# A change to a kernel

A Trainium2 kernel in raw Bass. Each change is traced through the code before it is run; then its result is given, and at the end why.

## The inputs

From the reference program:

~~~python
kernel_name = 'mk_conv_seq_d2_conv_nhwc128_r4_410a8e'
~~~

The reference program's inputs, by name, type and shape:

~~~text
x: float32 [1, 128, 128, 32]
L0_conv_ln1_w: float32 [32]
L0_conv_ln1_b: float32 [32]
L0_conv_left1: float32 [32, 32]
L0_conv_left2: float32 [32, 32]
L0_conv_right1: float32 [32, 32]
L0_conv_right2: float32 [32, 32]
L0_conv_ln2_w: float32 [32]
L0_conv_ln2_b: float32 [32]
L0_conv_out_w: float32 [32, 32]
L0_conv_gate: float32 [32, 32]
L1_conv_W_left: float32 [32, 32]
L1_conv_b_left: float32 [32]
L1_conv_W_right: float32 [32, 32]
L1_conv_b_right: float32 [32]
L1_conv_W_gate: float32 [32, 32]
L1_conv_b_gate: float32 [32]
L1_conv_W_eq: float32 [32, 32]
L1_conv_b_eq: float32 [32]
L1_conv_W_out: float32 [32, 32]
L1_conv_b_out: float32 [32]
L1_conv_ln_scale: float32 [32]
L1_conv_ln_bias: float32 [32]
~~~

## The kernel

This version passes the check below.

~~~python
import concourse.bass as bass
from concourse import mybir
from contextlib import ExitStack
P = 128
CH = 32
GRP = P // CH
CHUNKS = 8
SPC = P // CHUNKS
COLS = SPC * CH
BLK = COLS // P
EPS = 1e-5
MATS = ["left1", "right1", "left2", "right2", "gate0", "out0", "wleft", "weq", "wgate", "wright", "wout"]
VECS = ["ln1_w", "ln1_b", "ln2_w", "ln2_b", "b_left", "b_eq", "b_right", "b_gate", "b_out"]
ROWS = ["ln_scale", "ln_bias"]
SUMS1 = [(0, 8), (8, 16), (16, 32), (32, 48), (48, 64), (64, 96), (96, 112), (112, 128)]
ROOTS1 = [(0, 8), (8, 16), (16, 32), (32, 48), (48, 64), (64, 96), (96, 128)]
TURNS = [(0, 8), (8, 16)] + [(16 * n, 16 * n + 16) for n in range(1, 8)]
OWN_CENTRE = 1
WARM_UP = 10
SPLIT_FROM = 2
LOW_POOL = [2, 3]
LOW_DVE = [c for c in range(SPLIT_FROM, CHUNKS) if c not in LOW_POOL]
POOL_SQ = 5
FIRST2 = 3 * SPC
GATE0_BANK = [0, 1, 3, 4, 5, 6, 7, 3]
GATES_FIRST = 2
ROOTS3 = [(0, 2), (2, 4), (4, 6), (6, 7), (7, 8)]
ROOT3_AT = {5: 0, 7: 1, 9: 2}
SCALE_AT = {6: [0], 7: [1], 8: [2], 9: [3]}
BIAS_AT = {7: [0], 8: [1], 9: [2, 3]}
def holding(ranges, s):
    return next(n for n, (lo, hi) in enumerate(ranges) if lo <= s < hi)
def pair_layers(nc, x, weights, rows, out):
    fp32, fp32r = mybir.dt.float32, mybir.dt.float32r
    ALU, ACT, AX = mybir.AluOpType, mybir.ActivationFunctionType, mybir.AxisListType
    x_tok_dram = x[0].rearrange("s r c -> r s c")
    out_tok_dram = out[0].rearrange("s r c -> r s c")
    n_w = weights.shape[1]
    with ExitStack() as ctx:
        def sb(name, shape, dt=fp32):
            return ctx.enter_context(nc.sbuf_tensor(name, shape, dt))
        def sem(name):
            return ctx.enter_context(nc.semaphore(name))
        w_rep = sb("w_rep", [P, n_w])
        row_rep = sb("row_rep", [P, len(ROWS), CH])
        mask = sb("mask", [P, GRP, CH])
        ident = sb("ident", [P, P])
        centre_blk = sb("centre_blk", [P, P])
        lr_blk = sb("lr_blk", [P, GRP, 4, CH])
        lr_high = sb("lr_high", [P, GRP, 4, CH], fp32r)
        lr_low = sb("lr_low", [P, GRP, 4, CH], fp32r)
        gate0_blk = sb("gate0_blk", [P, P])
        out0_raw_blk = sb("out0_raw_blk", [P, P])
        out0_scaled = sb("out0_scaled", [P, CH])
        out0_blk = sb("out0_blk", [P, P])
        q_bias = sb("q_bias", [P, 1])
        leq = sb("leq", [P, CH])
        leq_blk = sb("leq_blk", [P, P])
        centre_scaled = sb("centre_scaled", [P, P])
        wout_scaled = sb("wout_scaled", [P, P])
        leq_bias = sb("leq_bias", [P, 1])
        gate1_bias = sb("gate1_bias", [P, 1])
        gate1_blk = sb("gate1_blk", [P, P])
        proj_high = sb("proj_high", [P, 2, P], fp32r)
        proj_low = sb("proj_low", [P, 2, P], fp32r)
        right_blk = sb("right_blk", [P, P])
        right_bias = sb("right_bias", [P, 1])
        wout_mean = sb("wout_mean", [P, 1])
        wout_c = sb("wout_c", [P, CH])
        wout_blk = sb("wout_blk", [P, P])
        x_tok = sb("x_tok", [P, P, CH])
        xc = sb("xc", [P, P, CH])
        sq = sb("sq", [P, P, CH])
        xnT = sb("xnT", [P, CHUNKS, COLS])
        xn_high = sb("xn_high", [P, 3, COLS], fp32r)
        xn_low = sb("xn_low", [P, 3, COLS], fp32r)
        sig_lr = sb("sig_lr", [P, 3, COLS])
        lr = sb("lr", [P, 2 * CH, P])
        p_sb = sb("p_sb", [P, CH, P])
        acc_p = sb("acc_p", [P, 4, P])
        acc_q = sb("acc_q", [P, 2, 4, P])
        gT = sb("gT", [P, CHUNKS, COLS])
        st = sb("st", [P, 3, P])
        sums1 = sb("sums1", [P, 4, P])
        std = sb("std", [P, 3, P])
        rstd = sb("rstd", [P, 3, P])
        eps = sb("eps", [P, 1])
        scratch = sb("scratch", [P, 1])
        t_tok = sb("t_tok", [P, 2, SPC, CH])
        tT = sb("tT", [P, 2, COLS])
        u = sb("u", [P, 2, COLS])
        x1T = sb("x1T", [P, 3, COLS])
        x1_high, x1_low = xn_high, xn_low
        x1_sum = sb("x1_sum", [P, CHUNKS, BLK])
        rsum = sb("rsum", [P, CHUNKS, BLK])
        sig1 = sb("sig1", [P, 2, COLS])
        o_a = sb("o_a", [P, 2, COLS])
        oT = sb("oT", [P, 2, COLS])
        p_sq = sq[:].rearrange("p s c -> p (s c)").rearrange("p (e s) -> p e s", s=P)
        y = lr[:, 0:CH, :].rearrange("p f s -> p (f s)").rearrange("p (s c) -> p s c", c=CH)
        yn = lr[:, CH:2 * CH, :].rearrange("p f s -> p (f s)").rearrange("p (s c) -> p s c", c=CH)
        bank = ctx.enter_context(nc.psum_tensor("bank", [P, 8, COLS], fp32))
        def vec(name):
            i = len(MATS) * CH + VECS.index(name)
            return w_rep[:, i:i + 1]
        def mat(name):
            i = MATS.index(name) * CH
            return w_rep[:, i:i + CH]
        x_in = [sem(f"x_in{b}") for b in range(len(SUMS1))]
        w_in, r_in, x_out = sem("w_in"), sem("r_in"), sem("x_out")
        zeroed, consts, blocks, centre_ready = sem("zeroed"), sem("consts"), sem("blocks"), sem("centre_ready")
        out0_scaled_ready, wprod, out0_ready = sem("out0_scaled_ready"), sem("wprod"), sem("out0_ready")
        wout_centred = sem("wout_centred")
        sum1, minus1, sumsq1, diff1 = sem("sum1"), sem("minus1"), sem("sumsq1"), sem("diff1")
        mean1, centred1_pool, squared1 = sem("mean1"), sem("centred1_pool"), sem("squared1")
        var1, root1, rstd1 = sem("var1"), sem("root1"), sem("rstd1")
        xn_ready, xn_pool = sem("xn_ready"), sem("xn_pool")
        lr_blk_ready, centre0 = sem("lr_blk_ready"), sem("centre0")
        step, eps_set, warm = sem("step"), sem("eps_set"), sem("warm")
        proj_split, x1_high_ready, x1_low_ready = sem("proj_split"), sem("x1_high_ready"), sem("x1_low_ready")
        lr_high_ready = sem("lr_high_ready")
        lr_split, xn_high_ready = sem("lr_split"), sem("xn_high_ready")
        xn_low_pool, xn_low_dve = sem("xn_low_pool"), sem("xn_low_dve")
        bo_ps, biases = sem("bo_ps"), sem("biases")
        xnT_ps, xnT_ready = sem("xnT_ps"), sem("xnT_ready")
        lr_ps, lr_sig, lr_ready = sem("lr_ps"), sem("lr_sig"), sem("lr_ready")
        tri_ps, p_ready, psq_ready = sem("tri_ps"), sem("p_ready"), sem("psq_ready")
        squares_pool, var2, root2, rstd2 = sem("squares_pool"), sem("var2"), sem("root2"), sem("rstd2")
        pool_step = sem("pool_step")
        g_ps, g_ready = sem("g_ps"), sem("g_ready")
        t0_ready, t_ready, tT_ps, tT_ready = sem("t0_ready"), sem("t_ready"), sem("tT_ps"), sem("tT_ready")
        q_ps, xT_ps, x1_ready = sem("q_ps"), sem("xT_ps"), sem("x1_ready")
        rs_ps, rs_ready, l_ps, g1_ps, sig1_ready = (
            sem("rs_ps"), sem("rs_ready"), sem("l_ps"), sem("g1_ps"), sem("sig1_ready"))
        oa_ready, oT_ready = sem("oa_ready"), sem("oT_ready")
        y_ps, y_ready, ysq_ready = sem("y_ps"), sem("y_ready"), sem("ysq_ready")
        var3, root3, rstd3 = sem("var3"), sem("root3"), sem("rstd3")
        out_scaled, ys_ps = sem("out_scaled"), sem("ys_ps")
        last_half, half_out = sem("last_half"), sem("half_out")
        scaled, final = sem("scaled"), sem("final")
        TT, Q, XT, L, G, RS, Y = 0, 1, 2, 3, 4, 5, 6
        SCALED = Q
        def low_bits(engine, c, done):
            return engine.tensor_tensor(xn_low[:, c % 3], xnT[:, c], xn_high[:, c % 3],
                                        ALU.subtract).then_inc(done, 1)
        block = ctx.enter_context(nc.Block())
        @block.sync
        def _(sp):
            for b, (lo, hi) in enumerate(SUMS1):
                sp.dma_start(x_tok[:, lo:hi, :], x_tok_dram[:, lo:hi, :]).then_inc(x_in[b], 16)
            for c in range(CHUNKS - 1):
                s = slice(c * SPC, (c + 1) * SPC)
                sp.wait_ge(final, c + 1)
                sp.dma_start(out_tok_dram[:, s, :], sq[:, s, :]).then_inc(x_out, 16)
            s = slice(P - SPC // 2, P)
            sp.wait_ge(last_half, 2)
            sp.dma_start(out_tok_dram[:, s, :], sq[:, s, :]).then_inc(x_out, 16)
            sp.wait_ge(x_out, 16 * CHUNKS)
        @block.gpsimd
        def _(pool):
            nc.gpsimd.memset(mask[:], 0.0).then_inc(zeroed, 1)
            nc.gpsimd.memset(ident[:], 0.0).then_inc(zeroed, 1)
            pool.wait_ge(zeroed, 2)
            nc.gpsimd.affine_select(out=ident[:], in_=ident[:], compare_op=ALU.not_equal, fill=1.0,
                                    base=0, pattern=[[-1, P]], channel_multiplier=1).then_inc(consts, 1)
            for g in range(GRP):
                pool.wait_ge(consts, 1 + g)
                nc.gpsimd.memset(mask[g * CH:(g + 1) * CH, g, :], 1.0).then_inc(consts, 1)
            def centre(b):
                lo, hi = SUMS1[b]
                pool.wait_ge(mean1, b + 1)
                nc.gpsimd.tensor_tensor(xc[:, lo:hi, :], x_tok[:, lo:hi, :],
                                        sums1[:, 0:1, lo:hi].rearrange("p a s -> p s a")
                                        .to_broadcast([P, hi - lo, CH]),
                                        ALU.subtract).then_inc(centred1_pool, 1)
            def normalise1(n):
                lo, hi = TURNS[n]
                pool.wait_ge(rstd1, holding(ROOTS1, lo) + 1)
                pool.wait_ge(centred1_pool, holding(SUMS1, lo) + 1 - OWN_CENTRE)
                nc.gpsimd.tensor_tensor(xc[:, lo:hi, :], xc[:, lo:hi, :],
                                        rstd[:, 0:1, lo:hi].rearrange("p a s -> p s a").to_broadcast([P, hi - lo, CH]),
                                        ALU.mult).then_inc(xn_pool, 1)
            def block_diagonal(dst, src):
                nc.gpsimd.tensor_tensor(dst.rearrange("p (g c) -> p g c", g=GRP),
                                        src.rearrange("p (a c) -> p a c", a=1).to_broadcast([P, GRP, CH]),
                                        mask[:], ALU.mult).then_inc(blocks, 1)
            def low(c):
                pool.wait_ge(xn_high_ready, c - SPLIT_FROM + 1)
                low_bits(nc.gpsimd, c, xn_low_pool)
            pool.wait_ge(consts, 5)
            pool.wait_ge(w_in, 16)
            nc.gpsimd.tensor_scalar(out0_scaled[:], mat("out0"), vec("ln2_w"), None, ALU.mult
                                    ).then_inc(out0_scaled_ready, 1)
            block_diagonal(out0_raw_blk[:], mat("out0"))
            nc.gpsimd.tensor_tensor(lr_blk[:],
                                    w_rep[:, 0:4 * CH].rearrange("p (a m c) -> p a m c", a=1, m=4)
                                    .to_broadcast([P, GRP, 4, CH]),
                                    mask[:].rearrange("p g (a c) -> p g a c", a=1).to_broadcast([P, GRP, 4, CH]),
                                    ALU.mult).then_inc(lr_blk_ready, 1)
            centre(1)
            for b in range(2, 6):
                centre(b)
                normalise1(b - 1)
            normalise1(5)
            normalise1(6)
            low(2)
            low(3)
            for b in (6, 7):
                centre(b)
            for n in (7, 8):
                normalise1(n)
            block_diagonal(gate0_blk[:], mat("gate0"))
            nc.gpsimd.tensor_tensor(leq[:], mat("wleft"), mat("weq"), ALU.add).then_inc(pool_step, 1)
            nc.gpsimd.tensor_tensor(leq_bias[:], vec("b_left"), vec("b_eq"), ALU.add).then_inc(pool_step, 1)
            pool.wait_ge(pool_step, 2)
            block_diagonal(leq_blk[:], leq[:])
            block_diagonal(gate1_blk[:], mat("wgate"))
            block_diagonal(right_blk[:], mat("wright"))
            pool.wait_ge(wout_centred, 1)
            block_diagonal(wout_blk[:], wout_c[:])
            pool.wait_ge(r_in, 16)
            pool.wait_ge(blocks, 6)
            for dst, blk in ((centre_scaled, centre_blk), (wout_scaled, wout_blk)):
                nc.gpsimd.tensor_tensor(dst[:].rearrange("p (g c) -> p g c", g=GRP),
                                        blk[:].rearrange("p (g c) -> p g c", g=GRP),
                                        row_rep[:, 0:1, :].to_broadcast([P, GRP, CH]), ALU.mult).then_inc(out_scaled, 1)
            for n, blk in enumerate((leq_blk, gate1_blk)):
                nc.gpsimd.tensor_copy(proj_high[:, n], blk[:]).then_inc(proj_split, 1)
            pool.wait_ge(proj_split, 2)
            for n, blk in enumerate((leq_blk, gate1_blk)):
                nc.gpsimd.tensor_tensor(proj_low[:, n], blk[:], proj_high[:, n],
                                        ALU.subtract).then_inc(proj_split, 1)
            for b in range(1, POOL_SQ):
                pool.wait_ge(psq_ready, b + 1)
                if b > 1:
                    pool.wait_ge(pool_step, 2 + b - 1)
                prev = p_sq[:, 0:4, :] if b == 1 else acc_q[:, 0]
                nc.gpsimd.tensor_tensor(acc_q[:, 0], prev, p_sq[:, 4 * b:4 * b + 4, :],
                                        ALU.add).then_inc(pool_step if b < POOL_SQ - 1 else squares_pool, 1)
            def normalise2(c):
                s = slice(c * SPC, (c + 1) * SPC)
                pool.wait_ge(rstd2, 1 if c * SPC < FIRST2 else 2)
                if c >= 2:
                    pool.wait_ge(tT_ps, c - 1)
                nc.gpsimd.tensor_tensor(t_tok[:, c % 2], p_sb[:, :, s].rearrange("p e s -> p s e"),
                                        rstd[:, 1:2, s].rearrange("p a s -> p s a").to_broadcast([P, SPC, CH]),
                                        ALU.mult).then_inc(t_ready, 1)
            def low1(c):
                pool.wait_ge(x1_high_ready, c + 1)
                if c >= 2:
                    pool.wait_ge(l_ps, c - 1)
                nc.gpsimd.tensor_tensor(x1_low[:, c % 2], x1T[:, c % 3], x1_high[:, c % 2],
                                        ALU.subtract).then_inc(x1_low_ready, 1)
            def times_right(c):
                pool.wait_ge(oa_ready, c + 1)
                pool.wait_ge(rs_ready, c // 2 + 1)
                if c >= 2:
                    pool.wait_ge(y_ps, c - 1)
                nc.gpsimd.tensor_tensor(oT[:, c % 2].rearrange("p (b k) -> p b k", b=BLK),
                                        o_a[:, c % 2].rearrange("p (b k) -> p b k", b=BLK),
                                        rsum[:, c:c + 1, :].rearrange("p a b -> p b a").to_broadcast([P, BLK, P]),
                                        ALU.mult).then_inc(oT_ready, 1)
            def bias3(c):
                s = slice(c * SPC, (c + 1) * SPC)
                pool.wait_ge(scaled, c + 1)
                nc.gpsimd.tensor_tensor(sq[:, s, :], yn[:, s, :], row_rep[:, 1:2, :].to_broadcast([P, SPC, CH]),
                                        ALU.add).then_inc(final, 1)
            normalise2(1)
            for i in range(CHUNKS + 2):
                if i >= 3 and i % 2:
                    times_right(i - 3)
                if 1 <= i - 1 < CHUNKS:
                    low1(i - 1)
                if i >= 3 and i % 2:
                    times_right(i - 2)
                if i + 2 < CHUNKS:
                    normalise2(i + 2)
                for c in BIAS_AT.get(i, []):
                    bias3(c)
            for c in range(4, CHUNKS - 1):
                bias3(c)
        @block.scalar
        def _(act):
            act.dma_start(w_rep[:], weights.rearrange("(a p) n -> a p n", a=1).to_broadcast([GRP, CH, n_w])
                          ).then_inc(w_in, 16)
            act.dma_start(row_rep[:], rows.rearrange("(a v) c -> a v c", a=1).to_broadcast([P, len(ROWS), CH])
                          ).then_inc(r_in, 16)
            def square1(b):
                lo, hi = SUMS1[b]
                act.wait_ge(x_in[b], 16)
                nc.scalar.activation(sq[:, lo:hi, :], x_tok[:, lo:hi, :], ACT.Square).then_inc(squared1, 1)
            def root(layer, lo, hi, done):
                nc.scalar.activation(std[:, layer, lo:hi], st[:, layer, lo:hi], ACT.Sqrt, scale=1.0 / CH,
                                     bias=eps[:]).then_inc(done, 1)
            def root1_of(b):
                lo, hi = ROOTS1[b]
                act.wait_ge(var1, holding(SUMS1, hi - 1) + 1)
                root(0, lo, hi, root1)
            def affine1(n):
                lo, hi = TURNS[n]
                c, cols = lo // SPC, slice(lo % SPC * CH, ((hi - 1) % SPC + 1) * CH)
                act.wait_ge(xnT_ps, n + 1)
                nc.scalar.activation(xnT[:, c, cols], bank[:, n % 2, cols], ACT.Identity, bias=vec("ln1_b"),
                                     scale=vec("ln1_w")).then_inc(xnT_ready, 1)
                if c >= SPLIT_FROM:
                    act.wait_ge(xnT_ready, n + 1)
                    nc.scalar.activation(xn_high[:, c % 3], xnT[:, c], ACT.Copy).then_inc(xn_high_ready, 1)
            def sigmoid_lr(c, h):
                j = 2 * c + h
                act.wait_ge(lr_ps, j + 1)
                if j >= 3:
                    act.wait_ge(lr_ready, j - 2)
                lo = 2 + 2 * (j % 3)
                src = bank[:, lo:lo + 2].rearrange("p b (s f) -> p (b s) f", f=4 * CH)
                nc.scalar.activation(sig_lr[:, j % 3].rearrange("p (s f) -> p s f", f=2 * CH),
                                     src[:, :, 0:2 * CH], ACT.Sigmoid).then_inc(lr_sig, 1)
            act.wait_ge(eps_set, 1)
            nc.scalar.activation(std[:, 0, 0:1], eps[:], ACT.Sqrt).then_inc(warm, 1)
            act.wait_ge(warm, 1)
            square1(0)
            square1(1)
            root1_of(0)
            square1(2)
            act.wait_ge(w_in, 16)
            affine1(0)
            root1_of(1)
            square1(3)
            root1_of(2)
            square1(4)
            affine1(1)
            root1_of(3)
            square1(5)
            act.wait_ge(lr_blk_ready, 1)
            nc.scalar.activation(lr_high[:], lr_blk[:], ACT.Copy).then_inc(lr_high_ready, 1)
            affine1(2)
            root1_of(4)
            square1(6)
            root1_of(5)
            for c in range(CHUNKS):
                sigmoid_lr(c, 0)
                if c == 0:
                    affine1(3)
                elif c < CHUNKS - 2:
                    affine1(c + 3)
                sigmoid_lr(c, 1)
                if c == 0:
                    square1(7)
                if c == 2:
                    root1_of(6)
            for b in range(8):
                act.wait_ge(tri_ps, b + 1)
                src = bank[:, b].rearrange("p (e s) -> p e s", e=4)
                nc.scalar.activation(p_sb[:, 4 * b:4 * b + 4, :], src, ACT.Copy).then_inc(p_ready, 1)
                nc.scalar.activation(p_sq[:, 4 * b:4 * b + 4, :], src, ACT.Square).then_inc(psq_ready, 1)
            def gate0(c):
                act.wait_ge(g_ps, c + 1)
                nc.scalar.activation(gT[:, c], bank[:, GATE0_BANK[c]], ACT.Sigmoid).then_inc(g_ready, 1)
            for c in range(GATES_FIRST):
                gate0(c)
            act.wait_ge(var2, 1)
            root(1, 0, FIRST2, root2)
            def evacuate_tT(c):
                act.wait_ge(tT_ps, c + 1)
                if c >= 2:
                    act.wait_ge(q_ps, c - 1)
                nc.scalar.activation(tT[:, c % 2], bank[:, TT], ACT.Copy).then_inc(tT_ready, 1)
            def high1(c):
                act.wait_ge(x1_ready, BLK * (c + 1))
                if c >= 2:
                    act.wait_ge(l_ps, c - 1)
                nc.scalar.activation(x1_high[:, c % 2], x1T[:, c % 3], ACT.Copy).then_inc(x1_high_ready, 1)
            def sums_of_right(m):
                act.wait_ge(rs_ps, m + 1)
                nc.scalar.activation(rsum[:, 2 * m:2 * m + 2].rearrange("p c b -> p (c b)"),
                                     bank[:, RS, 0:2 * BLK], ACT.Identity,
                                     bias=right_bias[:]).then_inc(rs_ready, 1)
            def gate1(c):
                act.wait_ge(g1_ps, c + 1)
                if c >= 2:
                    act.wait_ge(oa_ready, c - 1)
                nc.scalar.activation(sig1[:, c % 2], bank[:, G], ACT.Sigmoid, bias=gate1_bias[:]
                                     ).then_inc(sig1_ready, 1)
            def evacuate_y(c):
                s = slice(c * SPC, (c + 1) * SPC)
                src = bank[:, Y + c % 2].rearrange("p (s c) -> p s c", c=CH)
                act.wait_ge(y_ps, c + 1)
                nc.scalar.activation(sq[:, s, :], src, ACT.Square).then_inc(ysq_ready, 1)
                nc.scalar.activation(y[:, s, :], src, ACT.Copy).then_inc(y_ready, 1)
            def root3_of(b):
                act.wait_ge(var3, ROOTS3[b][1])
                root(2, ROOTS3[b][0] * SPC, ROOTS3[b][1] * SPC, root3)
            for i in range(CHUNKS + 3):
                if i < CHUNKS:
                    evacuate_tT(i)
                if i == 1:
                    act.wait_ge(var2, 2)
                    root(1, FIRST2, P, root2)
                    for c in range(GATES_FIRST, 4):
                        gate0(c)
                if i == 2:
                    for c in range(4, CHUNKS):
                        gate0(c)
                    act.wait_ge(biases, 3)
                if i >= 3 and i % 2 and i - 2 < CHUNKS:
                    sums_of_right((i - 3) // 2)
                if 0 <= i - 1 < CHUNKS:
                    high1(i - 1)
                if 0 <= i - 2 < CHUNKS:
                    gate1(i - 2)
                if i in ROOT3_AT:
                    root3_of(ROOT3_AT[i])
                if 0 <= i - 3 < CHUNKS:
                    evacuate_y(i - 3)
                if i in ROOT3_AT and i <= CHUNKS:
                    nc.scalar.activation(scratch[:], eps[:], ACT.Sigmoid)
            for b in range(len(ROOT3_AT), len(ROOTS3)):
                root3_of(b)
            s = slice(P - SPC, P - SPC // 2)
            act.wait_ge(last_half, 1)
            act.dma_start(out_tok_dram[:, s, :], sq[:, s, :]).then_inc(half_out, 16)
            act.wait_ge(half_out, 16)
        @block.vector
        def _(dve):
            steps = [0]
            def link(instruction):
                steps[0] += 1
                instruction.then_inc(step, 1)
                dve.wait_ge(step, steps[0])
            def add_x(b):
                lo, hi = SUMS1[b]
                dve.wait_ge(x_in[b], 16)
                nc.vector.tensor_reduce(sums1[:, 1, lo:hi], x_tok[:, lo:hi, :], AX.X, ALU.add).then_inc(sum1, 1)
            def mean(b):
                lo, hi = SUMS1[b]
                sums = sums1[:, 1, lo:hi]
                dve.wait_ge(sum1, b + 1)
                nc.vector.tensor_scalar(sums1[:, 0, lo:hi], sums, 1.0 / CH, None, ALU.mult).then_inc(mean1, 1)
                nc.vector.scalar_tensor_tensor(out=sums1[:, 2, lo:hi], in0=sums, scalar=-1.0 / CH, in1=sums,
                                               op0=ALU.mult, op1=ALU.mult).then_inc(minus1, 1)
            def add_squares(b):
                lo, hi = SUMS1[b]
                dve.wait_ge(squared1, b + 1)
                nc.vector.tensor_reduce(sums1[:, 3, lo:hi], sq[:, lo:hi, :], AX.X, ALU.add).then_inc(sumsq1, 1)
            def difference(first, last):
                lo, hi = SUMS1[first][0], SUMS1[last][1]
                dve.wait_ge(minus1, last + 1)
                dve.wait_ge(sumsq1, last + 1)
                nc.vector.tensor_tensor(st[:, 0, lo:hi], sums1[:, 3, lo:hi], sums1[:, 2, lo:hi],
                                        ALU.add).then_inc(diff1, last + 1 - first)
            def variance1(first, last):
                lo, hi = SUMS1[first][0], SUMS1[last][1]
                dve.wait_ge(diff1, last + 1)
                nc.vector.tensor_scalar(st[:, 0, lo:hi], st[:, 0, lo:hi], 0.0, None,
                                        ALU.max).then_inc(var1, last + 1 - first)
            def inverse1(b):
                lo, hi = ROOTS1[b]
                dve.wait_ge(root1, b + 1)
                nc.vector.reciprocal(rstd[:, 0, lo:hi], std[:, 0, lo:hi]).then_inc(rstd1, 1)
            def multiply_lr(c, h):
                j = 2 * c + h
                s = slice(c * SPC + h * SPC // 2, c * SPC + (h + 1) * SPC // 2)
                lo = 2 + 2 * (j % 3)
                src = bank[:, lo:lo + 2].rearrange("p b (s f) -> p (b s) f", f=4 * CH)
                dve.wait_ge(lr_sig, j + 1)
                nc.vector.tensor_tensor(lr[:, :, s].rearrange("p f s -> p s f"), src[:, :, 2 * CH:4 * CH],
                                        sig_lr[:, j % 3].rearrange("p (s f) -> p s f", f=2 * CH),
                                        ALU.mult).then_inc(lr_ready, 1)
            nc.vector.memset(eps[:], EPS).then_inc(eps_set, 1)
            dve.wait_ge(consts, 5)
            nc.vector.scalar_tensor_tensor(out=centre_blk[:], in0=mask[:].rearrange("p g c -> p (g c)"),
                                           scalar=-1.0 / CH, in1=ident[:], op0=ALU.mult,
                                           op1=ALU.add).then_inc(centre_ready, 1)
            add_x(0)
            mean(0)
            add_squares(0)
            difference(0, 0)
            variance1(0, 0)
            lo, hi = SUMS1[0]
            dve.wait_ge(mean1, 1)
            nc.vector.tensor_tensor(xc[:, lo:hi, :], x_tok[:, lo:hi, :],
                                    sums1[:, 0:1, lo:hi].rearrange("p a s -> p s a").to_broadcast([P, hi - lo, CH]),
                                    ALU.subtract).then_inc(centre0, 1)
            add_x(1)
            inverse1(0)
            mean(1)
            dve.wait_ge(centre0, 1)
            dve.wait_ge(rstd1, 1)
            nc.vector.tensor_tensor(xc[:, lo:hi, :], xc[:, lo:hi, :],
                                    rstd[:, 0:1, lo:hi].rearrange("p a s -> p s a").to_broadcast([P, hi - lo, CH]),
                                    ALU.mult).then_inc(xn_ready, 1)
            add_squares(1)
            add_x(2)
            difference(1, 1)
            mean(2)
            variance1(1, 1)
            add_squares(2)
            inverse1(1)
            difference(2, 2)
            dve.wait_ge(wprod, 1)
            nc.vector.tensor_tensor(out0_blk[:].rearrange("p (g c) -> p g c", g=GRP),
                                    bank[:, 7, 0:CH].rearrange("p (a c) -> p a c", a=1).to_broadcast([P, GRP, CH]),
                                    mask[:], ALU.mult).then_inc(out0_ready, 1)
            variance1(2, 2)
            nc.vector.tensor_copy(q_bias[:], bank[:, 7, CH:CH + 1]).then_inc(out0_ready, 1)
            add_x(3)
            inverse1(2)
            mean(3)
            add_squares(3)
            add_x(4)
            difference(3, 3)
            mean(4)
            variance1(3, 3)
            add_squares(4)
            inverse1(3)
            difference(4, 4)
            add_x(5)
            variance1(4, 4)
            mean(5)
            add_squares(5)
            inverse1(4)
            difference(5, 5)
            dve.wait_ge(lr_high_ready, 1)
            variance1(5, 5)
            nc.vector.tensor_tensor(lr_low[:], lr_blk[:], lr_high[:], ALU.subtract).then_inc(lr_split, 1)
            inverse1(5)
            for c in range(CHUNKS):
                multiply_lr(c, 0)
                if c + 2 in LOW_DVE:
                    dve.wait_ge(xn_high_ready, c + 2 - SPLIT_FROM + 1)
                    low_bits(nc.vector, c + 2, xn_low_dve)
                if c == 1:
                    add_x(6)
                    add_x(7)
                    mean(6)
                    mean(7)
                multiply_lr(c, 1)
                if c == 1:
                    add_squares(6)
                    add_squares(7)
                    difference(6, 7)
                    variance1(6, 7)
                if c == 2:
                    inverse1(6)
                    dve.wait_ge(w_in, 16)
                    link(nc.vector.tensor_reduce(wout_mean[:], mat("wout"), AX.X, ALU.add))
                    link(nc.vector.tensor_scalar(wout_mean[:], wout_mean[:], 1.0 / CH, None, ALU.mult))
                    nc.vector.tensor_scalar(wout_c[:], mat("wout"), wout_mean[:], None, ALU.subtract
                                            ).then_inc(wout_centred, 1)
            dve.wait_ge(bo_ps, 1)
            dve.wait_ge(blocks, 5)
            nc.vector.tensor_tensor(leq_bias[:], leq_bias[:], bank[:, 1, 0:1], ALU.subtract).then_inc(biases, 1)
            nc.vector.tensor_tensor(gate1_bias[:], vec("b_gate"), bank[:, 1, 1:2], ALU.subtract).then_inc(biases, 1)
            link(nc.vector.tensor_tensor(right_bias[:], vec("b_right"), bank[:, 1, 2:3], ALU.subtract))
            nc.vector.tensor_scalar(right_bias[:], right_bias[:], float(P), None, ALU.mult).then_inc(biases, 1)
            def tick(instruction):
                steps[0] += 1
                instruction.then_inc(step, 1)
                return steps[0]
            for b in range(1, 7):
                dve.wait_ge(p_ready, b + 1)
                prev = p_sb[:, 0:4, :] if b == 1 else acc_p[:]
                link(nc.vector.tensor_tensor(acc_p[:], prev, p_sb[:, 4 * b:4 * b + 4, :], ALU.add))
                if b > POOL_SQ:
                    dve.wait_ge(psq_ready, b + 1)
                    prev = p_sq[:, 4 * POOL_SQ:4 * POOL_SQ + 4, :] if b == POOL_SQ + 1 else acc_q[:, 1]
                    link(nc.vector.tensor_tensor(acc_q[:, 1], prev, p_sq[:, 4 * b:4 * b + 4, :], ALU.add))
            def add_last_p(s):
                return tick(nc.vector.tensor_tensor(acc_p[:, :, s], acc_p[:, :, s], p_sb[:, 28:32, s], ALU.add))
            def variance2(s, p):
                q = tick(nc.vector.tensor_tensor(acc_q[:, 1, :, s], acc_q[:, 1, :, s], p_sq[:, 28:32, s], ALU.add))
                dve.wait_ge(step, p)
                p = tick(nc.vector.tensor_tensor(acc_p[:, 0:2, s], acc_p[:, 0:2, s], acc_p[:, 2:4, s], ALU.add))
                dve.wait_ge(step, q)
                q = tick(nc.vector.tensor_tensor(acc_q[:, 0, :, s], acc_q[:, 0, :, s], acc_q[:, 1, :, s], ALU.add))
                dve.wait_ge(step, p)
                p = tick(nc.vector.tensor_tensor(acc_p[:, 0, s], acc_p[:, 0, s], acc_p[:, 1, s], ALU.add))
                dve.wait_ge(step, q)
                q = tick(nc.vector.tensor_tensor(acc_q[:, 0, 0:2, s], acc_q[:, 0, 0:2, s], acc_q[:, 0, 2:4, s],
                                                 ALU.add))
                dve.wait_ge(step, p)
                p = tick(nc.vector.tensor_tensor(acc_p[:, 1, s], acc_p[:, 0, s], acc_p[:, 0, s], ALU.mult))
                dve.wait_ge(step, q)
                q = tick(nc.vector.tensor_tensor(acc_q[:, 0, 0, s], acc_q[:, 0, 0, s], acc_q[:, 0, 1, s], ALU.add))
                dve.wait_ge(step, q)
                link(nc.vector.scalar_tensor_tensor(out=st[:, 1, s], in0=acc_p[:, 1, s], scalar=-1.0 / CH,
                                                    in1=acc_q[:, 0, 0, s], op0=ALU.mult, op1=ALU.add))
                nc.vector.tensor_scalar(st[:, 1, s], st[:, 1, s], 0.0, None, ALU.max).then_inc(var2, 1)
            first, rest = slice(0, FIRST2), slice(FIRST2, P)
            dve.wait_ge(p_ready, 8)
            p = add_last_p(first)
            dve.wait_ge(psq_ready, 8)
            dve.wait_ge(squares_pool, 1)
            variance2(first, p)
            p = add_last_p(rest)
            dve.wait_ge(root2, 1)
            nc.vector.reciprocal(rstd[:, 1, first], std[:, 1, first]).then_inc(rstd2, 1)
            dve.wait_ge(rstd2, 1)
            nc.vector.tensor_tensor(t_tok[:, 0], p_sb[:, :, 0:SPC].rearrange("p e s -> p s e"),
                                    rstd[:, 1:2, 0:SPC].rearrange("p a s -> p s a").to_broadcast([P, SPC, CH]),
                                    ALU.mult).then_inc(t0_ready, 1)
            variance2(rest, p)
            def residual0(c):
                dve.wait_ge(q_ps, c + 1)
                dve.wait_ge(g_ready, c + 1)
                link(nc.vector.scalar_tensor_tensor(out=u[:, c % 2], in0=bank[:, Q], scalar=q_bias[:], in1=gT[:, c],
                                                    op0=ALU.add, op1=ALU.mult))
                dve.wait_ge(xT_ps, c + 1)
                if c >= 3:
                    dve.wait_ge(y_ps, c - 2)
                for j in range(BLK):
                    b = slice(j * P, (j + 1) * P)
                    nc.vector.scalar_tensor_tensor(out=x1T[:, c % 3, b], in0=bank[:, XT, b], scalar=vec("b_out"),
                                                   in1=u[:, c % 2, b], op0=ALU.add, op1=ALU.add,
                                                   accum_out=x1_sum[:, c, j:j + 1]).then_inc(x1_ready, 1)
            def gated1(c):
                dve.wait_ge(l_ps, c + 1)
                dve.wait_ge(sig1_ready, c + 1)
                if c >= 2:
                    dve.wait_ge(oT_ready, c - 1)
                nc.vector.scalar_tensor_tensor(out=o_a[:, c % 2], in0=bank[:, L], scalar=leq_bias[:],
                                               in1=sig1[:, c % 2], op0=ALU.add, op1=ALU.mult).then_inc(oa_ready, 1)
            def variance3(c):
                s = slice(c * SPC, (c + 1) * SPC)
                dve.wait_ge(ysq_ready, c + 1)
                nc.vector.tensor_reduce(st[:, 2, s], sq[:, s, :], AX.X, ALU.add).then_inc(var3, 1)
            def inverse3(b):
                lo, hi = ROOTS3[b][0] * SPC, ROOTS3[b][1] * SPC
                dve.wait_ge(root3, b + 1)
                nc.vector.reciprocal(rstd[:, 2, lo:hi], std[:, 2, lo:hi]).then_inc(rstd3, 1)
            def scale3(c):
                s = slice(c * SPC, (c + 1) * SPC)
                dve.wait_ge(rstd3, holding(ROOTS3, c) + 1)
                dve.wait_ge(y_ready, c + 1)
                link(nc.vector.tensor_tensor(yn[:, s, :], y[:, s, :],
                                             rstd[:, 2:3, s].rearrange("p a s -> p s a").to_broadcast([P, SPC, CH]),
                                             ALU.mult))
                nc.vector.tensor_tensor(yn[:, s, :], yn[:, s, :], row_rep[:, 0:1, :].to_broadcast([P, SPC, CH]),
                                        ALU.mult).then_inc(scaled, 1)
            def normalise3(c, lo, hi):
                dve.wait_ge(ys_ps, c - CHUNKS + 3)
                src = bank[:, SCALED + c % 2].rearrange("p (s c) -> p s c", c=CH)[:, lo - c * SPC:hi - c * SPC, :]
                nc.vector.tensor_tensor(yn[:, lo:hi, :], src,
                                        rstd[:, 2:3, lo:hi].rearrange("p a s -> p s a").to_broadcast([P, hi - lo, CH]),
                                        ALU.mult).then_inc(scaled, 1)
            dve.wait_ge(out0_ready, 2)
            for i in range(CHUNKS + 2):
                if 0 <= i - 1 < CHUNKS:
                    residual0(i - 1)
                if i == 1:
                    dve.wait_ge(x1_high_ready, 1)
                    nc.vector.tensor_tensor(x1_low[:, 0], x1T[:, 0], x1_high[:, 0], ALU.subtract
                                            ).then_inc(x1_low_ready, 1)
                    dve.wait_ge(root2, 2)
                    nc.vector.reciprocal(rstd[:, 1, rest], std[:, 1, rest]).then_inc(rstd2, 1)
                if i <= CHUNKS:
                    for c in SCALE_AT.get(i, []):
                        scale3(c)
                if 0 <= i - 4 < CHUNKS:
                    variance3(i - 4)
                if 0 <= i - 2 < CHUNKS:
                    gated1(i - 2)
                if i > CHUNKS:
                    for c in SCALE_AT.get(i, []):
                        scale3(c)
                if i in ROOT3_AT:
                    inverse3(ROOT3_AT[i])
            scale3(4)
            variance3(6)
            scale3(5)
            inverse3(3)
            variance3(7)
            dve.wait_ge(rstd3, len(ROOTS3) - 1)
            normalise3(6, 6 * SPC, 7 * SPC)
            inverse3(4)
            lo = (CHUNKS - 1) * SPC
            dve.wait_ge(rstd3, len(ROOTS3))
            for h in (lo, lo + SPC // 2):
                normalise3(7, h, h + SPC // 2)
            for n, h in enumerate((lo, lo + SPC // 2)):
                dve.wait_ge(scaled, CHUNKS + n)
                nc.vector.tensor_tensor(sq[:, h:h + SPC // 2, :], yn[:, h:h + SPC // 2, :],
                                        row_rep[:, 1:2, :].to_broadcast([P, SPC // 2, CH]), ALU.add
                                        ).then_inc(last_half, 1)
        @block.tensor
        def _(pe):
            def transpose_xn(n):
                lo, hi = TURNS[n]
                if n < OWN_CENTRE:
                    pe.wait_ge(xn_ready, n + 1)
                else:
                    pe.wait_ge(xn_pool, n + 1 - OWN_CENTRE)
                if n >= 2:
                    pe.wait_ge(xnT_ready, n - 1)
                for s in range(lo, hi, GRP):
                    k = s % SPC * CH
                    last = nc.tensor.transpose(bank[:, n % 2, k:k + P],
                                               xc[:, s:s + GRP, :].rearrange("p s c -> p (s c)"), ident[:])
                last.then_inc(xnT_ps, 1)
            def project_lr(c, h):
                j = 2 * c + h
                pe.wait_ge(xnT_ready, holding(TURNS, 8 * j) + 1)
                if j >= 3:
                    pe.wait_ge(lr_ready, j - 2)
                if j == 2 * SPLIT_FROM:
                    pe.wait_ge(lr_split, 1)
                if c in LOW_POOL:
                    pe.wait_ge(xn_low_pool, LOW_POOL.index(c) + 1)
                elif c in LOW_DVE:
                    pe.wait_ge(xn_low_dve, LOW_DVE.index(c) + 1)
                for n in range(2):
                    if j == 1 and n == 1:
                        transpose_xn(2)
                    k = 2 * h + n
                    b, cols = 2 + 2 * (j % 3) + n, slice(k * P, (k + 1) * P)
                    if c < SPLIT_FROM:
                        last = nc.tensor.matmul(bank[:, b], xnT[:, c, cols],
                                                lr_blk[:].rearrange("p g m c -> p (g m c)"), start=True, stop=True)
                        continue
                    high, low = (w[:].rearrange("p g m c -> p (g m c)") for w in (lr_high, lr_low))
                    nc.tensor.matmul(bank[:, b], xn_high[:, c % 3, cols], high, start=True, stop=False)
                    nc.tensor.matmul(bank[:, b], xn_high[:, c % 3, cols], low, start=False, stop=False)
                    last = nc.tensor.matmul(bank[:, b], xn_low[:, c % 3, cols], high, start=False, stop=True)
                last.then_inc(lr_ps, 1)
            pe.wait_ge(consts, 5)
            for _ in range(WARM_UP):
                nc.tensor.matmul(bank[:, 6, 0:P], ident[:], ident[:], start=True, stop=True)
            pe.wait_ge(centre_ready, 1)
            pe.wait_ge(out0_scaled_ready, 1)
            nc.tensor.matmul(bank[:, 7, 0:CH], centre_blk[:], out0_scaled[:], start=True, stop=True)
            pe.wait_ge(blocks, 1)
            nc.tensor.matmul(bank[:, 7, CH:CH + 1], out0_raw_blk[:], vec("ln2_b"), start=True, stop=True
                             ).then_inc(wprod, 1)
            transpose_xn(0)
            pe.wait_ge(lr_blk_ready, 1)
            for c in range(CHUNKS):
                if c == 1:
                    pe.wait_ge(out0_ready, 2)
                project_lr(c, 0)
                if c == 0:
                    transpose_xn(1)
                elif c < CHUNKS - 2:
                    transpose_xn(c + 3)
                project_lr(c, 1)
                if c == 0:
                    transpose_xn(3)
            pe.wait_ge(blocks, 6)
            pe.wait_ge(xnT_ready, len(TURNS))
            for n, blk in enumerate((leq_blk, gate1_blk, right_blk)):
                last = nc.tensor.matmul(bank[:, 1, n:n + 1], blk[:], vec("b_out"), start=True, stop=True)
            last.then_inc(bo_ps, 1)
            pe.wait_ge(lr_ready, 2 * CHUNKS)
            for e in range(CH):
                if e == 4:
                    pe.wait_ge(biases, 3)
                last = nc.tensor.matmul(bank[:, e // 4, (e % 4) * P:(e % 4 + 1) * P], lr[:, e, :], lr[:, CH + e, :],
                                        start=True, stop=True)
                if e % 4 == 3:
                    last.then_inc(tri_ps, 1)
            def project_gate0(c):
                b = GATE0_BANK[c]
                pe.wait_ge(psq_ready, b + 1)
                if b in GATE0_BANK[:c]:
                    pe.wait_ge(g_ready, GATE0_BANK.index(b) + 1)
                nc.tensor.matmul(bank[:, b], gate0_blk[:], xnT[:, c], start=True, stop=True).then_inc(g_ps, 1)
            def transpose_x(c):
                if c:
                    pe.wait_ge(x1_ready, BLK * c)
                else:
                    pe.wait_ge(psq_ready, XT + 1)
                for j in range(BLK):
                    s = c * SPC + j * GRP
                    last = nc.tensor.transpose(bank[:, XT, j * P:(j + 1) * P],
                                               x_tok[:, s:s + GRP, :].rearrange("p s c -> p (s c)"), ident[:])
                last.then_inc(xT_ps, 1)
            for c in range(6):
                project_gate0(c)
                if c == 3:
                    transpose_x(0)
            def transpose_t(c):
                if c == 0:
                    pe.wait_ge(t0_ready, 1)
                else:
                    pe.wait_ge(t_ready, c)
                pe.wait_ge(tT_ready, c) if c else pe.wait_ge(g_ready, TT + 1)
                for j in range(BLK):
                    last = nc.tensor.transpose(bank[:, TT, j * P:(j + 1) * P],
                                               t_tok[:, c % 2, j * GRP:(j + 1) * GRP, :].rearrange("p s c -> p (s c)"),
                                               ident[:])
                last.then_inc(tT_ps, 1)
            def project_q(c):
                pe.wait_ge(tT_ready, c + 1)
                if c:
                    pe.wait_ge(x1_ready, BLK * (c - 1) + 1)
                else:
                    pe.wait_ge(g_ready, Q + 1)
                nc.tensor.matmul(bank[:, Q], out0_blk[:], tT[:, c % 2], start=True, stop=True).then_inc(q_ps, 1)
                if c:
                    transpose_x(c)
            def project_sums(m):
                pe.wait_ge(x1_ready, 2 * BLK * (m + 1))
                pe.wait_ge(rs_ready, m) if m else pe.wait_ge(g_ready, GATE0_BANK.index(RS) + 1)
                nc.tensor.matmul(bank[:, RS, 0:2 * BLK], right_blk[:],
                                 x1_sum[:, 2 * m:2 * m + 2].rearrange("p c b -> p (c b)"), start=True, stop=True
                                 ).then_inc(rs_ps, 1)
            def project_split(c, b, n, done):
                nc.tensor.matmul(bank[:, b], proj_high[:, n], x1_high[:, c % 2], start=True, stop=False)
                nc.tensor.matmul(bank[:, b], proj_low[:, n], x1_high[:, c % 2], start=False, stop=False)
                pe.wait_ge(x1_low_ready, c + 1)
                nc.tensor.matmul(bank[:, b], proj_high[:, n], x1_low[:, c % 2], start=False, stop=True
                                 ).then_inc(done, 1)
            def project_1(c):
                pe.wait_ge(x1_high_ready, c + 1)
                if c:
                    pe.wait_ge(sig1_ready, c)
                else:
                    pe.wait_ge(proj_split, 4)
                project_split(c, G, 1, g1_ps)
                if c:
                    pe.wait_ge(oa_ready, c)
                else:
                    pe.wait_ge(g_ready, CHUNKS)
                project_split(c, L, 0, l_ps)
            def centre_y(c):
                b = Y + c % 2
                if c >= 2:
                    pe.wait_ge(y_ready, c - 1)
                elif c == 0:
                    pe.wait_ge(g_ready, CHUNKS)
                for j in range(BLK):
                    k = slice(j * P, (j + 1) * P)
                    nc.tensor.matmul(bank[:, b, k], x1T[:, c % 3, k], centre_blk[:], start=j == 0, stop=False,
                                     skip_group_check=True)
            def project_y(c):
                b = Y + c % 2
                pe.wait_ge(oT_ready, c + 1)
                for j in range(BLK):
                    k = slice(j * P, (j + 1) * P)
                    last = nc.tensor.matmul(bank[:, b, k], oT[:, c % 2, k], wout_blk[:], start=False,
                                            stop=j == BLK - 1, skip_group_check=True)
                last.then_inc(y_ps, 1)
            def project_scaled(c):
                for n, (lhs, rhs) in enumerate(((x1T[:, c % 3], centre_scaled), (oT[:, c % 2], wout_scaled))):
                    for j in range(BLK):
                        k = slice(j * P, (j + 1) * P)
                        last = nc.tensor.matmul(bank[:, SCALED + c % 2, k], lhs[:, k], rhs[:],
                                                start=n == 0 and j == 0, stop=n == 1 and j == BLK - 1,
                                                skip_group_check=True)
                last.then_inc(ys_ps, 1)
            for i in range(CHUNKS + 3):
                if i < CHUNKS:
                    transpose_t(i)
                if i == 0:
                    project_gate0(6)
                if 0 <= i - 1 < CHUNKS:
                    project_q(i - 1)
                if i == 2:
                    project_gate0(7)
                if i >= 3 and i % 2 and i - 2 < CHUNKS:
                    project_sums((i - 3) // 2)
                if 0 <= i - 3 < CHUNKS:
                    centre_y(i - 3)
                if 0 <= i - 2 < CHUNKS:
                    project_1(i - 2)
                if 0 <= i - 3 < CHUNKS:
                    project_y(i - 3)
            pe.wait_ge(out_scaled, 2)
            pe.wait_ge(x1_ready, BLK * CHUNKS)
            project_scaled(CHUNKS - 2)
            project_scaled(CHUNKS - 1)
def kernel(**inputs):
    import numpy as _np
    import concourse.bacc as _bacc
    from concourse import mybir as _mybir
    from concourse.bass_utils import run_bass_kernel_spmd as _run
    a = {k: _np.asarray(v) for k, v in inputs.items()}
    mats = [a["L0_conv_" + n] for n in ("left1", "right1", "left2", "right2", "gate", "out_w")]
    mats += [a["L1_conv_W_" + n] for n in ("left", "eq", "gate", "right", "out")]
    vecs = [a["L0_conv_" + n] for n in ("ln1_w", "ln1_b", "ln2_w", "ln2_b")]
    vecs += [a["L1_conv_b_" + n] for n in ("left", "eq", "right", "gate", "out")]
    rows = [a["L1_conv_ln_scale"], a["L1_conv_ln_bias"]]
    arrays = {
        "in_x": _np.ascontiguousarray(a["x"]),
        "in_weights": _np.concatenate(mats + [v[:, None] for v in vecs], axis=1),
        "in_rows": _np.stack(rows),
    }
    nc = _bacc.Bacc("TRN2", target_bir_lowering=False, num_devices=1)
    args = [nc.dram_tensor(n, v.shape, _mybir.dt.from_np(v.dtype), kind="ExternalInput").ap()
            for n, v in arrays.items()]
    args.append(nc.dram_tensor("out", a["x"].shape, _mybir.dt.float32, kind="ExternalOutput").ap())
    pair_layers(nc, *args)
    r = _run(nc, [arrays], core_ids=[0])
    return r.results[0]["out"]
~~~

## The check

Each version is built for the chip and then run in the instruction-level simulator with its race detector on. The run must end, and the outputs must be finite and agree with the reference within bounds. A version can fail by a data race, a semaphore race, a deadlock, NaN or inf, wrong values, a read of memory that it has not written, or a refusal by the build. The simulator fills memory that was never written with NaN and refuses most reads of bytes that still belong to an earlier tile.

## Change 1, to the kernel above

~~~diff
--- before.py
+++ after.py
@@ -395,10 +395,10 @@
                 if i == 1:
                     act.wait_ge(var2, 2)
                     root(1, FIRST2, P, root2)
-                    for c in range(GATES_FIRST, 4):
+                    for c in range(GATES_FIRST, 5):
                         gate0(c)
                 if i == 2:
-                    for c in range(4, CHUNKS):
+                    for c in range(5, CHUNKS):
                         gate0(c)
                     act.wait_ge(biases, 3)
                 if i >= 3 and i % 2 and i - 2 < CHUNKS:
@@ -647,11 +647,12 @@
                 if 0 <= i - 1 < CHUNKS:
                     residual0(i - 1)
                 if i == 1:
+                    dve.wait_ge(root2, 2)
+                    nc.vector.reciprocal(rstd[:, 1, rest], std[:, 1, rest]).then_inc(rstd2, 1)
+                if i == 2:
                     dve.wait_ge(x1_high_ready, 1)
                     nc.vector.tensor_tensor(x1_low[:, 0], x1T[:, 0], x1_high[:, 0], ALU.subtract
                                             ).then_inc(x1_low_ready, 1)
-                    dve.wait_ge(root2, 2)
-                    nc.vector.reciprocal(rstd[:, 1, rest], std[:, 1, rest]).then_inc(rstd2, 1)
                 if i <= CHUNKS:
                     for c in SCALE_AT.get(i, []):
                         scale3(c)
~~~

### Trace

1. The hunks.
- Scalar queue, i == 1: `range(GATES_FIRST, 4)` becomes `range(GATES_FIRST, 5)`, so gate0(4) moves ahead of high1(0). It touches bank 5, gT[:, 4], g_ps and g_ready.
- Scalar queue, i == 2: the range starts at 5, leaving gates 5, 6 and 7.
- Vector queue, i == 1: only the root2 wait and the reciprocal of `rest` (rstd2) stay.
- Vector queue, i == 2: the chunk-0 `x1_low` subtraction and its wait on x1_high_ready now come after residual0(1). It touches x1_low[:, 0], x1T[:, 0], x1_high[:, 0] and x1_low_ready.

2. Does gate0(4) at i = 1 wait on something later? It waits g_ps >= 5. The tensor queue runs `for c in range(6): project_gate0(c)` before transpose_t(0), and project_gate0(4) needs psq_ready >= 6, given by the earlier pair-product loop. The gates still run 2, 3, 4, 5, 6, 7, so each g_ready count keeps its meaning. project_gate0(7) wants g_ready >= GATE0_BANK.index(3) + 1 = 3, met at i = 1. The scalar side closes.

3. Does the earlier reciprocal block? root2 reaches 2 from `root(1, FIRST2, P, root2)` at scalar i = 1, which needs var2 >= 2 from variance2(rest), issued before the vector loop. rstd2 reaches 2 sooner than before. normalise2(3) and later wait for that 2, while normalise2(1) and normalise2(2) wait for 1.

4. Can moving the subtraction deadlock? Vector i = 2 begins with residual0(1): q_ps >= 2, g_ready >= 2, xT_ps >= 2. On the tensor queue at i = 2, transpose_t(2) and project_q(1), which includes transpose_x(1), precede project_1(0), the first wait on x1_low_ready. project_q(1) needs tT_ready >= 2 and x1_ready >= 1, and transpose_x(1) needs x1_ready >= 4, both x1_ready counts from residual0(0). Then the subtraction needs x1_high_ready >= 1 from high1(0) at scalar i = 1. gated1(0) with l_ps >= 1 comes after it on the vector queue. There is no cycle.

5. Are the subtraction's operands still alive? x1T[:, 0] is next written by residual0(3). x1_high[:, 0] is next written by high1(2) after l_ps >= 1, and x1_low[:, 0] by low1(2) after l_ps >= 1. If l_ps 1 really follows the subtraction, these hold, and that order depends on the wait in project_split.

6. Who can meet that wait? project_split(0, G, 1, g1_ps) has `pe.wait_ge(x1_low_ready, c + 1)`, that is >= 1. Two engines increment it: the vector subtraction for chunk 0, and GpSimd low1(c) for c = 1..7. low1(1) runs at GpSimd i = 2 and waits only x1_high_ready >= 2; its l_ps wait starts at c = 2.

7. Order before the change: x1_high_ready 2 comes from high1(1), which waits x1_ready >= 8. The last four of those came from residual0(1), queued on the vector engine behind the subtraction. The vector queue is strict FIFO and a next op that is held waits for the pipe to drain; residual0(1) also has a `link` wait on a later instruction's completion before its x1_ready increments. So the chunk-0 increment came before the chunk-1 increment.

8. Order now: residual0(1) brings x1_ready to 8, then the subtraction is issued. high1(1) on the scalar queue can start at 8, giving x1_high_ready = 2, and low1(1) follows on GpSimd. Is there another chain from the subtraction to low1(1)? high1(1) stands behind gate0(7), which needs g_ps 8 from project_gate0(7), but that precedes project_1(0) on the tensor queue. The scalar wait `biases` >= 3 is older. GpSimd's preceding normalise2(3) needs rstd2 >= 2 and tT_ps >= 2, both before the subtraction. Nothing links them. The value 1 may come from either engine.

9. Consequence: if low1(1) increments first, the tensor queue passes >= 1 and reads x1_low[:, 0] while the vector engine may not have written it. For c = 1 the wait is >= 2 and needs both, so only the first wait is ambiguous. On likely timings the subtraction finishes first, so values would probably be right; the missing order remains.

10. Weighing: no deadlock, no illegal operand. The certain defect is the wait x1_low_ready >= 1 with two unordered incrementing engines. The unordered access to x1_low[:, 0] follows from the same hole and ranks second. The forecast is a semaphore race reported on x1_low_ready.

Verdict before the run: it fails with a semaphore race (chance of passing: 5 in 100).

### Result

The version failed with a semaphore race.

~~~text
SemaphoreRace: Pool (I-178) increments semaphore 138:x1_low_ready from 1 to 2 and is not ordered after PE (I-1228)'s wait for it >= 1, which can be met by DVE (I-785) (incremented it to 1) and also by this update: on hardware the wait may pass after either.
~~~

## Trying a fix

Steps 6 to 9 found this fault: Pool (I-178) is low1(1), DVE (I-785) is the moved chunk-0 subtraction, and PE (I-1228) is the wait of project_split(0, G, 1, g1_ps) for x1_low_ready >= 1. The repair puts low1(1) behind the DVE increment.

~~~diff
--- before.py
+++ after.py
@@ -248,4 +248,6 @@
             def low1(c):
                 pool.wait_ge(x1_high_ready, c + 1)
+                if c == 1:
+                    pool.wait_ge(x1_low_ready, 1)
                 if c >= 2:
                     pool.wait_ge(l_ps, c - 1)
~~~

Only the DVE subtraction can now bring x1_low_ready to 1, and the Pool increment to 2 follows it. The new risk is a cycle: the subtraction needs residual0(1) and x1_high_ready >= 1. The tT path to residual0(1) needs normalise2(1) and normalise2(2), both before low1(1) on Pool. No cycle appears. Later reuse of buffer 0 waits for l_ps, which now follows the subtraction. A hidden second race is the remaining doubt. Chance of passing: 94 in 100.

The patched version passed the check.

The pass confirms that holding Pool's `low1(1)` until the vector subtraction has counted closes the reported race without a deadlock; the patched version was not run on a chip. The patch cures the fault and keeps both moves of the change. It gives up the overlap of `low1(1)` with that subtraction. By the code, the same wait in `high1(1)` would also do, but would hold the scalar copy too; that form was not run.

## Why change 1 failed

The message shows a breach of this rule: a wait must not be open to an update that is ordered neither after the wait nor after the increments it counted. Before the change the subtraction stood ahead of `residual0(1)` on the vector queue, and `high1(1)` needs that call's output.

On a chip the tensor engine could have read `x1_low[:, 0]` before it was written. Timing probably favours the vector engine.

The trace in hindsight. The forecast was right. Steps 6 to 8 decided it. Step 9 has one false claim, "so only the first wait is ambiguous". `project_1(0)` calls `project_split` twice, for G and for L, so two waits for >= 1 were exposed. Its claim that >= 2 needs both updates holds: `low1(2)` needs `x1_high_ready` 3, hence `residual0(2)`, which is queued after the subtraction and has a `link` wait.

The data race on `x1_low[:, 0]` ranked second was not reported. The patched version closes it as well, since `x1_low_ready` can reach 1 only by the subtraction that writes those bytes.

To carry over. When an increment is moved later on its queue and another engine increments the same semaphore, check whether the work now ahead of it releases that other engine. The old position may have been the only thing fixing which update meets the lowest wait.
